# A change to a kernel

A Trainium2 kernel in raw Bass. Each change is traced through the code before it is run; then its result is given, and at the end why.

## The inputs

The reference program's inputs, by name, type and shape:

~~~text
x: float32 [4, 512, 512]
ctx_512: float32 [4, 512, 128]
L0_attn_Wq: float32 [512, 512]
L0_attn_Wk: float32 [512, 512]
L0_attn_Wv: float32 [512, 512]
L0_attn_Wo: float32 [512, 512]
L0_attn_gate: float32 [1, 16, 1, 1]
L0_xattn_Wq: float32 [128, 128]
L0_xattn_Wk: float32 [128, 128]
L0_xattn_gamma_raw: float32 []
L0_ffn_w_cls: float32 [64, 512]
L0_ffn_bias: float32 [64]
L0_ffn_w_gate_up: float32 [32, 512, 512]
L0_ffn_w_down: float32 [32, 256, 512]
L1_attn_w_q: float32 [512, 512]
L1_attn_w_k: float32 [512, 512]
L1_attn_w_v: float32 [512, 512]
L1_attn_w_o: float32 [512, 512]
L1_xattn_Wq: float32 [512, 512]
L1_xattn_Wkv_expand: float32 [1024, 128]
L1_xattn_Wout: float32 [512, 512]
L1_ffn_W1: float32 [2048, 512]
L1_ffn_W2: float32 [512, 2048]
L1_ffn_W3: float32 [2048, 512]
~~~

## The kernel

This version passes the check below. Parts that the changes do not touch are left out, as marked.

~~~python
from contextlib import ExitStack, contextmanager
from dataclasses import dataclass
import concourse.bass as bass
from concourse import mybir
ALU = mybir.AluOpType
ACT = mybir.ActivationFunctionType
AX = mybir.AxisListType
F32 = mybir.dt.float32
F32R = mybir.dt.float32r
BF16 = mybir.dt.bfloat16
I32 = mybir.dt.int32
U32 = mybir.dt.uint32
P = 128
B, S, D = 4, 512, 512
T = B * S
NT = S // P
NC = D // P
H, HD = 16, 32
HID = 2048
HC = P // HD
L = 128
# ... lines 22 to 48 left out
def constants(nc, env):
    with semaphores(nc) as take, ExitStack() as ctx:
# ... lines 51 to 69 stand in the diff
        def _(dve):
            dve.wait_ge(done, 6)
            dve.tensor_copy(env.ident_r[:], ident[:]).then_inc(copied, 1)
            dve.wait_ge(copied, 1)
def load_weights(nc, env, tag, jobs, also=None, pool_aside=None, dve_aside=None):
    stages = [(n, r) for n, (w, _, _) in enumerate(jobs) for r in range(w.shape[0] // 512)]
    with semaphores(nc) as take, ExitStack() as ctx:
        sem = lambda n: take(f"{tag}_{n}")
        raw = ctx.enter_context(nc.sbuf_tensor(f"{tag}_raw", [P, 2, NT, 512], F32))
        ps = ctx.enter_context(nc.psum_tensor(f"{tag}_ps", [P, 8, 512], F32))
        loaded = [sem(f"loaded{i}") for i in range(2)]
        turned, high_done, low_done, plain_done = sem("turned"), sem("high_done"), sem("low_done"), sem("plain_done")
        assert all(low is not None for _, _, low in jobs[:-1]) and jobs[-1][1].shape[1] <= 8
        block = ctx.enter_context(nc.Block())
        banks = []
# ... lines 85 to 128 left out
    def __init__(self, nc, sem, per, start=None):
        self.sem, self.per, self.start = sem, per, per if start is None else start
# ... lines 131 to 139 left out
def attention_layers(nc, env, tag, x_in, x_mid, x_out, wqT, wkT, wvT, woT, routed, ctx_in, cross_wq, cross_wkv, cross_wo, xs_all, got, w13T, w2_mixed, late_out):
    LAYERS = 2
    ALL = LAYERS * B
    G = ALL * NC
    QUAD, PAIRS, STACKS, KROWS = HC, 2 * NT, 3, 3 * HD
    with semaphores(nc) as take, ExitStack() as ctx:
        def sb(name, shape, dtype=F32):
            return ctx.enter_context(nc.sbuf_tensor(f"{tag}_{name}", shape, dtype))
        def sem(name):
            return take(f"{tag}_{name}")
# ... lines 150 to 242 left out
        probs = sb("probs", [P, 2, QUAD, S])
# ... lines 244 to 254 left out
        def place(*key):
            turn[key] = len(turn)
        STEPS = range(1 - NC, G + 2)
        UNITS = {(1, 1): ("o", 0), (1, 4): ("o", 1), (1, 6): ("x", 0), (2, 3): ("v", 0), (3, 3): ("v", 1)}
        def has(g):
            return 0 <= g < G
# ... lines 261 to 296 left out
        def banks(key, lo=0, hi=512):
            n = turn[key] % 3
            return ps[:, 2 * n:2 * n + 2, lo:hi]
        def bank(key, i, lo=0, hi=512, rows=P):
            return ps[0:rows, 2 * (turn[key] % 3) + i, lo:hi]
# ... lines 302 to 304 left out
        LAST = (ALL - 1, 1)
# ... lines 306 to 312 left out
        def free(key):
            return drained[turn[key] % 3]
        def wait_drained(eng, *key):
            eng.wait_ge(free(key), turn[key] // 3 + 1)
# ... lines 317 to 403 left out
            def claim(*key):
                if turn[key] >= 3:
                    pe.wait_ge(free(key), turn[key] // 3)
                return key
# ... lines 408 to 713 left out
        def _(pool):
# ... lines 715 to 726 left out
            for g in STEPS:
# ... lines 728 to 744 left out
                if g % NC == 0 and 1 <= g // NC + 1 < ALL:
# ... lines 746 to 752 stand in the diff
    with semaphores(nc) as take, ExitStack() as ctx:
        def sb(name, shape, dtype=F32):
            return ctx.enter_context(nc.sbuf_tensor(f"{tag}_{name}", shape, dtype))
        def sem(name):
            return take(f"{tag}_{name}")
        def pair(name, shape):
            return sb(f"{name}_hi", shape, F32R), sb(f"{name}_lo", shape, F32R)
        wqT, wkT, wvT, woT = pair("wq", [P, NC, D]), pair("wk", [P, NC, D]), pair("wv", [P, NC, D]), sb("wo", [P, NC, D])
# ... lines 761 to 796 left out
        part = sb("part", [P, 4, S], F32R)
        qk = sb("qk", [P, STACKS, 2, QUAD, S], F32R)
# ... lines 799 to 811 stand in the diff
        OUT_AT = {(0, PAIRS): 0, (1, 1): 1, (1, 3): 2, (1, 5): 3}
        VALUES_AT = {(2, 0): 0, (2, PAIRS): 1}
        def has(g):
            return 0 <= g < G
        def chunk(g):
            return CHUNKS[g % NC]
# ... lines 818 to 826 left out
        def linear_unit(g, s, first):
# ... lines 828 to 835 stand in the diff
# ... lines 836 to 840 left out
        def spare(m):
            return turn2 if m % 2 == 0 else turn1
# ... lines 843 to 848 stand in the diff
                    place("kq", g, s)
# ... lines 850 to 864 left out
            if g % 2 and has(g + 3):
                place("p", g + 3)
                place("p", g + 4)
            if out_unit(g, PAIRS):
# ... lines 869 to 874 stand in the diff
        def bank(key, i, lo=0, hi=512, rows=P):
            return ps[0:rows, 2 * (turn[key] % 3) + i, lo:hi]
        drained = [sem(f"drained{i}") for i in range(3)]
        stack_in, mx_in = [sem(f"stack_in{i}") for i in range(STACKS)], sem("mx_in")
        res_in, res_out, const_in = sem("res_in"), sem("res_out"), sem("const_in")
        ones_set, rows_set, gates = sem("ones_set"), sem("rows_set"), sem("gates")
        xT_ready, xT_hi, p_ready, v_ready = sem("xT_ready"), sem("xT_hi"), sem("p_ready"), sem("v_ready")
        mul1, rot1, mul2, mul3, rot2 = sem("mul1"), sem("rot1"), sem("mul2"), sem("mul3"), sem("rot2")
# ... lines 883 to 885 left out
# ... lines 886 to 891 stand in the diff
            eng.wait_ge(free(key), turn[key] // 3 + 1)
# ... lines 893 to 901 stand in the diff
# ... lines 902 to 914 left out
            for g in STEPS:
# ... lines 916 to 922 left out
                if c == 1 and b >= 1:
                    store(b - 1, 0)
# ... lines 925 to 930 stand in the diff
# ... lines 931 to 935 left out
        def _(pe):
            def claim(*key):
                if turn[key] >= 3:
                    pe.wait_ge(free(key), turn[key] // 3)
                return key
# ... lines 941 to 1036 left out
            def outputs(b, t):
                pe.wait_ge(o_done, NC * (b + 1))
                key = claim("o", b, t)
# ... lines 1040 to 1045 stand in the diff
                    if linear_unit(g, s, 3) is not None:
# ... lines 1047 to 1070 left out
                if out_unit(g, PAIRS):
# ... lines 1072 to 1077 stand in the diff
                t, w = s // 2, s % 2
# ... lines 1079 to 1084 stand in the diff
                src = turn1 if m % 2 == 0 else raw[1]
                act.wait_ge(rot1 if m % 2 == 0 else rot2, m // 2 + 1)
# ... lines 1087 to 1104 left out
            def maxima_rows(g):
                wait_drained(act, "mx", g)
# ... lines 1107 to 1115 stand in the diff
                for s in range(PAIRS):
# ... lines 1117 to 1151 left out
                    if turn_unit(g, s) is not None:
                        b = turn_unit(g, s)
# ... lines 1154 to 1159 stand in the diff
                    feature_exp(g + 3)
                if g % 2 and has(g + 3):
                    for i in range(2):
                        act.wait_ge(p_ready, g + 3 + i + 1)
# ... lines 1164 to 1169 stand in the diff
                t, w = s // 2, s % 2
# ... lines 1171 to 1174 left out
            def maxima_rows(g):
# ... lines 1176 to 1181 left out
                dve.tensor_tensor(mrow[:, 1, :], first, mrow[:, 0, :].bitcast(F32), ALU.subtract).then_inc(free(("mx", g)), 1)
            def reciprocals(g, t):
# ... lines 1184 to 1190 stand in the diff
                dve.tensor_tensor(turn1[:], raw[0][:], table(cosT, m), ALU.mult).then_inc(mul1, 1)
# ... lines 1192 to 1196 left out
            def feature(m):
                dve.wait_ge(feat_exp, m + 1)
                dve.wait_ge(feat_relu, m + 1)
# ... lines 1200 to 1206 stand in the diff
                dve.tensor_tensor(heads(spare(m)[:, 1, P:2 * P]), bank(("m", m), 1, P, P + HD).rearrange("p (o w) -> p o w", o=1).to_broadcast([P, HC, HD]), mask,
                                  ALU.mult).then_inc(free(("m", m)), 1)
# ... lines 1209 to 1215 left out
            def gate_shares():
# ... lines 1217 to 1219 left out
                for j in range(HC):
                    quarter = slice(j * HD, (j + 1) * HD)
                    dve.reciprocal(g_sig[quarter, :], gate_e[quarter, :].rearrange("p (c j) -> p j c", j=HC)[:, j, :]).then_inc(gates, 1)
                dve.wait_ge(gates, 2 + HC)
# ... lines 1224 to 1229 stand in the diff
                if g == STEPS[0] + 1:
                    gate_shares()
                for s in range(PAIRS):
# ... lines 1233 to 1236 left out
                    if g % 2 == 0 and has(g + 2):
# ... lines 1238 to 1241 left out
                        if s == 3:
# ... lines 1243 to 1248 stand in the diff
                        for t in (s - 5,) if s < 7 else (2, 3):
# ... lines 1250 to 1274 left out
        def _(pool):
            def low(m):
                pool.wait_ge(p_hi, m + 1)
                pool.tensor_tensor(part[:, 0:4:3, :], features(m)[:], part[:, 1:3, :].bitcast(F32), ALU.subtract).then_inc(p_lo, 1)
            def normalise(g):
                pool.wait_ge(rec_done, NT * (g + 1))
                pool.tensor_tensor(weighed[:, 0, :], weighed[:, 0, :], weighed[:, 1, :], ALU.mult).then_inc(norm_done, 1)
                pool.wait_ge(norm_done, g + 1)
                pool.wait_ge(l_done, g + 1)
                if g >= NC:
                    pool.wait_ge(y_ready, NT * (g // NC))
                pool.tensor_tensor(oT[:, chunk(g), :], weighed[:, 0, :], lin[:, g % LINS, :], ALU.add).then_inc(o_done, 1)
            def linear(m):
# ... lines 1288 to 1345 stand in the diff
        cin = shared_rows[:, 2].rearrange("p k (t l) -> p k t l", l=L)
        cT, qT, kT = sb("cT", [P, S]), sb("qT", [P, S]), sb("kT", [P, S])
        sim, adjacent = first_gu, sb("adjacent", [P, NT, S])
        signed = sb("signed", [P, 2, MOST, S])
        act_signs, dve_flags = sb("act_signs", [P, MOST, S], BF16), sb("dve_flags", [P, MOST, S], BF16)
        total, sign, offset, test, half, base = (sb(n, [P, 2, MOST]) for n in ("total", "sign", "offset", "test", "half", "base"))
        steps, powers = sb("steps", [P, 2, MOST, MANTISSA]), sb("powers", [P, MANTISSA])
        reached, spare, bound = sb("reached", [P, MOST]), sb("spare", [P, 3, MOST]), sb("bound", [P, MOST])
        work, top = sb("work", [P, 2, S]), sb("top", [P, NT, 8])
# ... lines 1355 to 1360 left out
        bias_sb = sb("bias", [P, E_ALL])
        iota_i, iota = sb("iota_i", [P, E_ALL], I32), sb("iota", [P, E_ALL])
        before, ones = sb("before", [P, P], BF16), sb("ones", [P, P], BF16)
# ... lines 1364 to 1370 left out
        mask = sb("mask", [P, NT, E_ROUTED], BF16)
        place = sb("place", [P, NT, E_ROUTED])
# ... lines 1373 to 1377 left out
        ps = ctx.enter_context(nc.psum_tensor(f"{tag}_ps", [P, 8, 512], F32))
# ... lines 1379 to 1389 left out
        counted_to, updated, scaled = ([sem(f"{n}{j}") for j in range(MOST)] for n in ("counted_to", "updated", "scaled"))
        pool_step, maxed, struck = sem("pool_step"), sem("maxed"), sem("struck")
        checked, bounds, tanh_done, masked, adj, adjT = (sem(n) for n in ("checked", "bounds", "tanh_done", "masked", "adj", "adjT"))
# ... lines 1393 to 1395 left out
        exp_done, route, counted, slots_done = (sem(n) for n in ("exp_done", "route", "counted", "slots_done"))
        scattered = [sem(f"scattered{i}") for i in range(2)]
        had_in, aside_in, aside_stored = sem("had_in"), [sem(f"aside_in{i}") for i in range(RAWS)], [sem(f"aside_stored{i}") for i in range(KEPT)]
        aside_ready, aside_kept = sem("aside_ready"), sem("aside_kept")
# ... lines 1400 to 1410 left out
        def asides(b):
            return range(sum(IN_BATCH[:b]), sum(IN_BATCH[:b + 1]) if b < B else ASIDES)
        def loads_until(i):
            return sum(1 for n in range(i) if n % KINDS != MIXED)
        def stores_until(i):
            return sum(1 for n in range(i) if n % KINDS != W2)
# ... lines 1417 to 1429 stand in the diff
            x_tiles, out_tiles, ctx_tiles = (ap.rearrange("(b t p) d -> b p t d", p=P, t=NT) for ap in (x_in, x_out, ctx_in))
            sp.dma_start(w_raw[:, 0, :], wq).then_inc(in_sem, 16)
# ... lines 1432 to 1498 left out
        def _(pe):
            def queries_keys(b):
# ... lines 1501 to 1508 stand in the diff
                pe.wait_ge(kept_qk, 3 * b + 1)
# ... lines 1510 to 1604 left out
        def _(act):
# ... lines 1606 to 1622 left out
            def count(b, r, j):
                i = b % 2
                if r == 0:
                    act.wait_ge(sim_copied, NT * b + j + 1)
                    if runs(j, b):
                        act.wait_ge(updated[j], runs(j, b) * sum(UPDATES))
                    src, against = sim[:, i, j, :], 0.0
                else:
                    act.wait_ge(updated[j], updates(j, b, r - 1))
                    src, against = signed[:, i, j, :], test[:, i, j:j + 1]
                if r == 1:
                    act.activation(src, sim[:, i, j, :], ACT.Copy, scale=sign[:, i, j:j + 1]).then_inc(scaled[j], 1)
                    act.wait_ge(scaled[j], runs(j, b) + 1)
                act.activation(act_signs[:, j, :], src, ACT.Sign, scale=-1.0, bias=against, accum_out=total[:, i, j:j + 1]).then_inc(counted_to[j], 1)
# ... lines 1637 to 1646 left out
            def keep_aside(n):
# ... lines 1648 to 1656 left out
                if kind == MIXED:
                    act.mul(aside_out[:, m % KEPT, :], src, HID ** -0.5).then_inc(aside_kept, 1)
# ... lines 1659 to 1667 stand in the diff
            act.wait_ge(prep_pe, 3)
            act.copy(wcT[:].rearrange("p c e -> p (c e)"), ps[:, 2, 0:NC * E_ALL]).then_inc(prep_act, 1)
# ... lines 1670 to 1672 left out
            for b in range(B):
                if b:
                    sigmoids(b - 1)
# ... lines 1676 to 1682 stand in the diff
                        keep_normed(b - 1)
# ... lines 1684 to 1702 left out
        def _(dve):
# ... lines 1704 to 1716 left out
            dve.tensor_scalar(gam[:, 2:3], gam[:, 1:2], 0.25, None, ALU.mult).then_inc(prep_dve, 1)
# ... lines 1718 to 1726 stand in the diff
                for r in range(lo, hi):
                    for t in tiles_here:
# ... lines 1729 to 1756 left out
            def blend_x(b):
# ... lines 1758 to 1767 left out
                for t in range(NT):
# ... lines 1769 to 1775 stand in the diff
                                      accum_out=reached[:, j:j + 1]).then_inc(checked, 1)
                dve.wait_ge(checked, at + n)
                dve.scalar_tensor_tensor(out=spare[:, 0, 0:n], in0=reached[:, 0:n], scalar=2.0, in1=offset[:, i, 0:n], op0=ALU.mult, op1=ALU.add
                                         ).then_inc(bounds, 1)
                dve.wait_ge(bounds, done + 1)
                dve.scalar_tensor_tensor(out=spare[:, 1, 0:n], in0=spare[:, 0, 0:n], scalar=S + 0.5, in1=steps[:, i, 0:n, MANTISSA - 1],
                                         op0=ALU.is_lt, op1=ALU.mult).then_inc(bounds, 1)
                dve.wait_ge(bounds, done + 2)
                dve.tensor_tensor(spare[:, 2, 0:n], test[:, i, 0:n], spare[:, 1, 0:n], ALU.subtract).then_inc(bounds, 1)
                dve.wait_ge(bounds, done + 3)
                dve.tensor_tensor(bound[:, 0:n], spare[:, 2, 0:n], sign[:, i, 0:n], ALU.mult).then_inc(bounds, 2)
                dve.wait_ge(bounds, done + 5)
# ... lines 1788 to 1794 stand in the diff
                    dve.scalar_tensor_tensor(out=adjacent[:, t, :], in0=adjacent[:, t, :], scalar=1.0, in1=sim[:, b % 2, t, :],
                                             op0=ALU.add, op1=ALU.mult).then_inc(adj, 1)
# ... lines 1797 to 1803 left out
            def normalize(b):
# ... lines 1805 to 1807 left out
                for t in range(NT):
# ... lines 1809 to 1815 stand in the diff
                    add_adjacency(b)
# ... lines 1817 to 1832 left out
                def step(ins, wait=True):
                    ins.then_inc(route, 1)
                    n[0] += 1
                    if wait:
                        dve.wait_ge(route, n[0])
# ... lines 1838 to 1912 left out
        def _(pool):
            n = [0]
            def step(ins):
                ins.then_inc(pool_step, 1)
                n[0] += 1
                pool.wait_ge(pool_step, n[0])
# ... lines 1919 to 1965 left out
            for b in range(B):
                sent = TESTS - LATE
                for r in range(TESTS):
                    for j in range(COUNTED[b]):
# ... lines 1970 to 1976 stand in the diff
# ... lines 1977 to 1987 left out
I_DIM = 256
def experts(nc, env, tag, slot_rows, out_rows, w_gate_up, w_down, w2T, w2_mixed, raw_gu, raw_d, shared_x, shared_rows):
    F = 2 * I_DIM // P
    G = I_DIM // P
    CT = CAP // P
    PAIRS = E_ROUTED // 2
    with semaphores(nc) as take, ExitStack() as ctx:
        def sb(name, shape, dtype=F32):
            return ctx.enter_context(nc.sbuf_tensor(f"{tag}_{name}", shape, dtype))
# ... lines 1997 to 2000 left out
        rows = sb("rows", [P, 2, CT, D])
# ... lines 2002 to 2156 left out
            def low(dst, src, hi, sig):
                dve.tensor_tensor(dst, src, hi.bitcast(F32), ALU.subtract).then_inc(sig.sem, 1)
# ... lines 2159 to 2212 left out
        def sb(name, shape, dtype=F32):
            return ctx.enter_context(nc.sbuf_tensor(f"{tag}_{name}", shape, dtype))
        def sem(name):
            return take(f"{tag}_{name}")
# ... lines 2217 to 2228 left out
        def place(*key):
            turn[key] = len(turn)
# ... lines 2231 to 2239 left out
        def chunk(k):
            return ff_chunk(first, slab, k)
        def bank(key, i):
            return ps[:, 2 * (turn[key] % 2) + i, :]
# ... lines 2244 to 2247 left out
        def free(key):
            return drained[turn[key] % 2]
# ... lines 2250 to 2294 left out
            def claim(*key):
                if turn[key] >= 2:
                    pe.wait_ge(free(key), turn[key] // 2)
                return key
# ... lines 2299 to 2435 left out
def decoder(nc, arg, out):
    env = Env()
    env.cos, env.sin = arg["cos"], arg["sin"]
    x = arg["x"].rearrange("b s d -> (b s) d")
    context = arg["ctx_512"].rearrange("b s d -> (b s) d")
    steps = [nc.dram_tensor(f"x_after_{n}", [T, D], F32).ap()
             for n in ("attn0", "graph", "experts", "attn1", "cross")]
    w13T = nc.dram_tensor("w13T", [HID, 2 * D], F32).ap()
    w2T, w2_mixed = nc.dram_tensor("w2T", [HID, D], F32).ap(), nc.dram_tensor("w2_mixed", [HID, D], F32).ap()
    slot_rows = nc.dram_tensor("slot_rows", [SLOTS, D], F32).ap()
# ... lines 2446 to 2455 stand in the diff
        with ExitStack() as moe:
            slots = moe.enter_context(nc.sbuf_tensor("slots", [P, B * NT * TOPK], I32))
            weights = moe.enter_context(nc.sbuf_tensor("weights", [P, B * NT * TOPK], F32))
            wqT, wkT, wvT = ([moe.enter_context(nc.sbuf_tensor(f"at_{n}_{part}", [P, NC, D], F32R)) for part in ("hi", "lo")] for n in ("wq", "wk", "wv"))
            woT = moe.enter_context(nc.sbuf_tensor("at_wo", [P, NC, D], F32))
            late_jobs = [(arg["L1_attn_w_q"], *wqT), (arg["L1_attn_w_k"], *wkT), (arg["L1_attn_w_v"], *wvT), (arg["L1_attn_w_o"], woT, None)]
            first = moe.enter_context(ExitStack())
            first_gu = first.enter_context(nc.sbuf_tensor("first_gu", [P, 2, NC, 2 * I_DIM], F32))
            first_d = first.enter_context(nc.sbuf_tensor("first_d", [P, 2, I_DIM // P, D], F32))
# ... lines 2465 to 2471 stand in the diff
                             arg["L1_xattn_Wkv_expand"], arg["L1_xattn_Wout"], shared_x, shared_rows, w13T, w2_mixed, late_out)
        network(nc, env, "ff", steps[4], out.rearrange("b s d -> (b s) d"), w13T, w2_mixed, shared_x, shared_rows, late_out)
# ... lines 2474 to 2488 left out
    arrays, arg = {}, {}
# ... lines 2490 to 2494 left out
        arg[name] = nc.dram_tensor(f"in_{name}_dram", a.shape, _mybir.dt.from_np(a.dtype), kind="ExternalInput").ap()
# ... lines 2496 to 2499 left out
~~~

## The check

Each version is built for the chip and then run in the instruction-level simulator with its race detector on. The run must end, and the outputs must be finite and agree with the reference within bounds. A version can fail by a data race, a semaphore race, a deadlock, NaN or inf, wrong values, a read of memory that it has not written, or a refusal by the build. The simulator fills memory that was never written with NaN and refuses most reads of bytes that still belong to an earlier tile. The race detector takes semaphore waits and drains, with what follows from them, as order. Queue order serves between TensorE's matmuls and transposes, except in the row-tile case below; on another engine it does not order a compute instruction's write after an earlier compute instruction's read, whatever the distance. It also counts as data races, when nothing orders them, two engines on one PSUM bank and 32-partition quadrant, reads included; two matmuls from different row tiles of one tiling mode into one bank and quadrant; and two Pool instructions in which different Q7 cores both read or both write the same 16 partitions, the cores being counted from each operand's start partition. A wait on an engine's compute instruction covers its earlier compute instructions. Most reads of SBUF or PSUM bytes last written under another tensor's name are refused, padding included.

## Change 1, to the kernel above

~~~diff
--- before.py
+++ after.py
@@ -51,19 +51,19 @@
         done = take("const_done")
         copied = take("const_copied")
         block = ctx.enter_context(nc.Block())
-        ident = env.ident
+        ident = ctx.enter_context(nc.sbuf_tensor("ident_raw", [P, P], F32))
         @block.gpsimd
         def _(pool):
             pool.memset(ident[:], 0.0).then_inc(done, 1)
             pool.memset(env.minus_half[:], -0.5).then_inc(done, 1)
             pool.memset(env.blockmask[:], 1.0).then_inc(done, 1)
             pool.wait_ge(done, 3)
-            mask = env.blockmask[:].rearrange("p (h w) -> p h w", w=HD + 1)
+            mask = env.blockmask[:]
             pool.affine_select(out=mask, in_=mask, compare_op=ALU.is_ge, fill=0.0, base=0,
-                               pattern=[[-HD, HC], [0, HD + 1]], channel_multiplier=1).then_inc(done, 1)
+                               pattern=[[-HD, HC]], channel_multiplier=1).then_inc(done, 1)
             pool.wait_ge(done, 4)
             pool.affine_select(out=mask, in_=mask, compare_op=ALU.is_ge, fill=0.0, base=HD - 1,
-                               pattern=[[HD, HC], [0, HD + 1]], channel_multiplier=-1).then_inc(done, 1)
+                               pattern=[[HD, HC]], channel_multiplier=-1).then_inc(done, 1)
             pool.affine_select(out=ident[:], in_=ident[:], compare_op=ALU.not_equal, fill=1.0, base=0,
                                pattern=[[-1, P]], channel_multiplier=1).then_inc(done, 1)
         @block.vector
@@ -746,7 +746,21 @@
                     rstds(g // NC + 1)
                 if g == G:
                     rstds(ALL)
-def attention_linear(nc, env, tag, x_in, x_out, wq, wk, wv, wo, gate):
+EXPONENT, MANTISSA = 8, 23
+TESTS = 1 + EXPONENT + MANTISSA
+UPDATES = [3] + [1] * (EXPONENT - 1) + [2] + [1] * MANTISSA
+GRAPH_HEADS = 4
+GRAPH_TOP = max(1, int(S * 0.3))
+GRAPH_SCALE = 1.0 / ((L // GRAPH_HEADS) ** 0.5 * GRAPH_HEADS)
+OFFSET = float(S + 1 - 2 * GRAPH_TOP)
+@dataclass
+class Search:
+    ctx_in: object
+    wq: object
+    wk: object
+    found: object
+    rows: object
+def attention_linear(nc, env, tag, x_in, x_out, wq, wk, wv, wo, gate, search):
     G = B * NC
     QUAD, PAIRS, STACKS, KROWS, LINS = HC, 2 * NT, 3, 3 * HD, 3
     CHUNKS = (0, 2, 1, 3)
@@ -799,13 +813,21 @@
         probs = sb("probs", [P, 2, QUAD, S])
         res = sb("res", [P, D])
         weighed = sb("weighed", [P, 2, S])
-        cosT, sinT = sb("cosT", [P, NC // 2, S]), sb("sinT", [P, NC // 2, S])
+        cosT, sinT = sb("cosT", [P, 1, S]), sb("sinT", [P, 1, S])
         raw = [sb(f"raw{i}", [P, 2, S]) for i in range(2)]
         turn1, turn2 = sb("turn1", [P, 2, S]), sb("turn2", [P, 2, S])
         lin = sb("lin", [P, LINS, S])
         gate_e, g_sig, g_not = sb("gate_e", [P, H]), sb("g_sig", [P, NC]), sb("g_not", [P, NC])
         ones = sb("ones", [P, HD])
         negmax, mrow = sb("negmax", [P, 2, NT * QUAD]), sb("mrow", [NT * QUAD, 2, P], F32R)
+        HALF = 2
+        signed, signs = sb("signed", [P, HALF, S]), sb("signs", [P, S], BF16)
+        small = sb("small", [P, 10, NT])
+        total, sign, offset, test, half_step, base, reached = (small[:, n] for n in range(7))
+        spare3, steps, powers = small[:, 7:10], sb("steps", [P, HALF, MANTISSA]), sb("powers", [P, MANTISSA])
+        scratch = probs[:].rearrange("p a b c -> p (a b c)")
+        graph_raw, graph_wT = scratch[:, 0:2 * L], scratch[:, 2 * L:4 * L]
+        graph_in, graph_cT, graph_qk, graph_kept = (scratch[:, n * S:(n + w) * S] for n, w in ((1, 1), (2, 1), (3, 2), (5, 2)))
         ps = ctx.enter_context(nc.psum_tensor(f"{tag}_ps", [P, 8, 512], F32))
         NUM, SUMS = 6, 7
         STEPS = range(1 - NC, G + 2)
@@ -828,8 +850,8 @@
             m = g + 1 + (s - first) // 3
             return m if g % 2 and s >= first and (s - first) % 3 == 0 and has(m) else None
         def table(which, m):
-            c = chunk(m)
-            return which[:, c:c + 1, :].to_broadcast([P, 2, S])
+            assert chunk(m) < NC // 2
+            return which[:, 0:1, :].to_broadcast([P, 2, S])
         def reciprocal_parts(g, s):
             if g % 2:
                 return (s - 2,) if 2 <= s < 2 + NT else ()
@@ -843,6 +865,19 @@
         turn = {}
         def place(*key):
             turn[key] = len(turn)
+        COUNTS = [[(r, HALF * h + j) for r in range(TESTS) for j in range(HALF)] for h in range(2)]
+        FIRST_AT = (-1, NC * 2)
+        CHECK_AT = ((7, 4), (G, 0))
+        def counts_at(g, s):
+            for h in range(2):
+                n = PAIRS * (g - FIRST_AT[h]) + s
+                if 0 <= n < len(COUNTS[h]):
+                    return [COUNTS[h][n]]
+            return []
+        def values_of(j):
+            return signed[:, j % HALF, :]
+        def updates(r):
+            return sum(UPDATES[:r + 1])
         for g in STEPS:
             for s in range(PAIRS):
                 if has(g):
@@ -869,6 +904,9 @@
                 place("o", *out_unit(g, PAIRS))
             if values_unit(g, PAIRS):
                 place("v", *values_unit(g, PAIRS))
+            if g == -2:
+                for n in range(4):
+                    place("g", n)
         def banks(key):
             n = turn[key] % 3
             return ps[:, 2 * n:2 * n + 2, :]
@@ -886,6 +924,10 @@
         qk_ready, kq_ready, mx_ready, mx_hi = sem("qk_ready"), sem("kq_ready"), sem("mx_ready"), sem("mx_hi")
         values_done, sums_done, values_out, sums_out = (sem(n) for n in ("values_done", "sums_done", "values_out", "sums_out"))
         rec_done, norm_done, o_done, y_ready = (sem(n) for n in ("rec_done", "norm_done", "o_done", "y_ready"))
+        search_in, graph_ready, kept, kept_out, kept_in = sem("search_in"), sem("graph_ready"), sem("graph_kept"), sem("kept_out"), sem("kept_in")
+        gate_in, counted = sem("gate_in"), sem("counted")
+        updated, scaled = ([sem(f"{n}{j}") for j in range(NT)] for n in ("updated", "scaled"))
+        powers_done, pool_step, checked, bounds = sem("powers_done"), sem("pool_step"), sem("checked"), sem("bounds")
         def free(key):
             return drained[turn[key] % 3]
         def wait_drained(eng, *key):
@@ -893,9 +935,18 @@
         block = ctx.enter_context(nc.Block())
         @block.sync
         def _(sp):
-            for dst, src in ((cosT, env.cos), (sinT, env.sin)):
-                sp.dma_start(dst[:], src.rearrange("(c p) s -> p c s", p=P)).then_inc(const_in, 16)
-            sp.dma_start(gate_e[:], gate.rearrange("a h b c -> (a b c h)").partition_broadcast(P)).then_inc(const_in, 16)
+            def load_tables(m):
+                if m:
+                    sp.wait_ge(const_in, 32 * (m // 2))
+                    sp.wait_ge(mul2, m // 2)
+                    sp.wait_ge(mul3, m // 2)
+                for dst, src in ((cosT, env.cos), (sinT, env.sin)):
+                    sp.dma_start(dst[:, 0, :], src[chunk(m) * P:(chunk(m) + 1) * P, :]).then_inc(const_in, 16)
+            load_tables(0)
+            sp.dma_start(gate_e[:], gate.rearrange("a h b c -> (a b c h)").partition_broadcast(P)).then_inc(gate_in, 16)
+            sp.dma_start(graph_raw[:, 0:L], search.wq).then_inc(search_in, 16)
+            sp.dma_start(graph_raw[:, L:2 * L], search.wk).then_inc(search_in, 16)
+            sp.dma_start(graph_in.rearrange("p (t l) -> p t l", l=L), search.ctx_in.rearrange("(b t p) d -> b p t d", p=P, t=NT)[0]).then_inc(search_in, 16)
             def stack(g):
                 sp.wait_ge(p_lo, g + 1)
                 if g >= STACKS:
@@ -925,6 +976,15 @@
                     load_residual(b - 1, 1)
                 if has(g + 2):
                     stack(g + 2)
+                if g == -1:
+                    sp.wait_ge(kept, 1)
+                    sp.dma_start(search.rows, graph_kept.rearrange("p (t s) -> p t s", t=HALF)).then_inc(kept_out, 16)
+                if g == FIRST_AT[1] - 1:
+                    sp.wait_ge(kept_out, 16)
+                    sp.wait_ge(checked, HALF)
+                    sp.dma_start(signed[:], search.rows).then_inc(kept_in, 16)
+                if g % 2 and g + 3 and has(g + 3):
+                    load_tables(g + 3)
                 if c == 1 and b >= 1:
                     store(b - 1, 1)
                     load_residual(b - 1, 2)
@@ -1040,6 +1100,26 @@
                 for dc in range(NC):
                     mm = pe.matmul(bank(key, 0), oT[:, dc, t * P:(t + 1) * P], woT[:, dc, :], start=dc == 0, stop=dc == NC - 1, skip_group_check=True)
                 mm.then_inc(y_ready, 1)
+            def turn_graph():
+                pe.wait_ge(search_in, 48)
+                claim("g", 0)
+                for n in range(2):
+                    pe.transpose(bank(("g", 0), 0, n * L, (n + 1) * L), graph_raw[:, n * L:(n + 1) * L], env.ident[:])
+                for t in range(NT):
+                    mm = pe.transpose(bank(("g", 0), 1, t * P, (t + 1) * P), graph_in[:, t * L:(t + 1) * L], env.ident[:])
+                mm.then_inc(graph_ready, 1)
+                wait_drained(pe, "g", 0)
+                claim("g", 1)
+                for n in range(2):
+                    mm = pe.matmul(bank(("g", 1), n), graph_wT[:, n * L:(n + 1) * L], graph_cT, start=True, stop=True)
+                mm.then_inc(graph_ready, 1)
+                wait_drained(pe, "g", 1)
+                for u in range(2):
+                    key = claim("g", 2 + u)
+                    for i in range(2):
+                        t = 2 * u + i
+                        mm = pe.matmul(bank(key, i), graph_qk[:, t * P:(t + 1) * P], graph_qk[:, S:2 * S], start=True, stop=True)
+                    mm.then_inc(graph_ready, 1)
             pe.wait_ge(ones_set, 1)
             for g in STEPS:
                 for s in range(PAIRS):
@@ -1072,6 +1152,8 @@
                     outputs(*out_unit(g, PAIRS))
                 if values_unit(g, PAIRS):
                     values(*values_unit(g, PAIRS))
+                if g == -2:
+                    turn_graph()
         @block.scalar
         def _(act):
             def exponentials(g, s):
@@ -1079,6 +1161,8 @@
                 act.wait_ge(kq_ready, PAIRS * g + s + 1)
                 if NT * g + t >= 2:
                     act.wait_ge(sums_done, NT * g + t - 1)
+                if NT * g + t == 0:
+                    act.wait_ge(kept_out, 16)
                 act.activation(probs[:, t % 2, 2 * w:2 * w + 2, :], banks(("kq", g, s)), ACT.Exp, scale=SCALE
                                ).then_inc(free(("kq", g, s)), 1)
             def high(m):
@@ -1107,9 +1191,37 @@
                 for r in range(2):
                     act.dma_start(qk[KROWS + r:KROWS + r + 1, g % STACKS, 0].rearrange("o j (t k) -> o (j t) k", k=P).bitcast(F32),
                                   mrow[:, r, :].bitcast(F32)).then_inc(mx_in, 16)
+            def keep_graph():
+                act.wait_ge(graph_ready, 1)
+                act.copy(graph_wT, bank(("g", 0), 0, 0, 2 * L))
+                act.copy(graph_cT, bank(("g", 0), 1)).then_inc(free(("g", 0)), 1)
+                act.wait_ge(graph_ready, 2)
+                act.copy(graph_qk.rearrange("p (n s) -> p n s", n=2), banks(("g", 1))).then_inc(free(("g", 1)), 1)
+                act.wait_ge(graph_ready, 3)
+                act.copy(signed[:], banks(("g", 2))).then_inc(free(("g", 2)), 1)
+                act.wait_ge(graph_ready, 4)
+                act.copy(graph_kept.rearrange("p (t s) -> p t s", t=HALF), banks(("g", 3))).then_inc(free(("g", 3)), 1)
+                act.sem_inc(kept, 1)
+            def count(r, j):
+                n = j // HALF * len(COUNTS[0]) + COUNTS[j // HALF].index((r, j))
+                if n:
+                    act.wait_ge(counted, n)
+                if r == 0:
+                    if j < HALF:
+                        wait_drained(act, "g", 2)
+                    else:
+                        act.wait_ge(kept_in, 16)
+                    against = 0.0
+                else:
+                    act.wait_ge(updated[j], updates(r - 1))
+                    against = test[:, j:j + 1]
+                if r == 1:
+                    act.activation(values_of(j), values_of(j), ACT.Copy, scale=sign[:, j:j + 1]).then_inc(scaled[j], 1)
+                    act.wait_ge(scaled[j], 1)
+                act.activation(signs[:], values_of(j), ACT.Sign, scale=-1.0, bias=against, accum_out=total[:, j:j + 1]).then_inc(counted, 1)
             for g in STEPS:
                 if g == STEPS[0] + 1:
-                    act.wait_ge(const_in, 16 * 3)
+                    act.wait_ge(gate_in, 16)
                     act.activation(gate_e[:], gate_e[:], ACT.Exp, scale=-1.0).then_inc(gates, 1)
                 if g == -1:
                     act.wait_ge(gates, 2 + 2 * HC)
@@ -1154,6 +1266,8 @@
                         for i in range(2):
                             act.wait_ge(xT_ready, 2 * b + i + 1)
                             act.copy(xnT[0][:, 2 * i:2 * i + 2, :], banks(("xT", b, i))).then_inc(xT_hi, 1)
+                    for r, j in counts_at(g, s):
+                        count(r, j)
                 if has(g + 1):
                     maxima_rows(g + 1)
                 if g % 2 == 0 and has(g + 3):
@@ -1164,6 +1278,8 @@
                         act.copy(raw[i][:], banks(("p", g + 3 + i))).then_inc(free(("p", g + 3 + i)), 1)
                 if values_unit(g, PAIRS):
                     values_copy(*values_unit(g, PAIRS))
+                if g == -2:
+                    keep_graph()
         @block.vector
         def _(dve):
             def maxima(g, s):
@@ -1184,7 +1300,7 @@
                 dve.wait_ge(sums_out, g + 1)
                 dve.reciprocal(weighed[:, 1, t * P:(t + 1) * P], weighed[:, 1, t * P:(t + 1) * P]).then_inc(rec_done, 1)
             def rotate_first(m):
-                dve.wait_ge(const_in, 16 * 3)
+                dve.wait_ge(const_in, 32 * (m // 2 + 1))
                 wait_drained(dve, "p", m + 1)
                 if m >= 1:
                     dve.wait_ge(l_done, m)
@@ -1200,7 +1316,7 @@
                 dve.scalar_tensor_tensor(out=features(m)[:], in0=raw[0][:], scalar=1.0, in1=features(m)[:],
                                          op0=ALU.min, op1=ALU.add).then_inc(feat_done, 1)
             def memory_out(m):
-                mask = env.blockmask[:].rearrange("p (h w) -> p h w", w=HD + 1)[:, :, 0:HD]
+                mask = env.blockmask[:].rearrange("p (h w) -> p h w", w=1).to_broadcast([P, HC, HD])
                 dve.wait_ge(mem_ready, m + 1)
                 heads = lambda ap: ap.rearrange("p (h w) -> p h w", w=HD)
                 dve.tensor_tensor(heads(spare(m)[:, 1, 0:P]), heads(bank(("m", m), 1, 0, P)), mask, ALU.mult).then_inc(mem_done, 1)
@@ -1224,6 +1340,22 @@
                 for j in range(HC):
                     quarter = slice(j * HD, (j + 1) * HD)
                     dve.tensor_scalar(g_not[quarter, :], g_sig[quarter, :], -1.0, 1.0, ALU.mult, ALU.add).then_inc(gates, 1)
+            def exact_bounds(h):
+                here = slice(HALF * h, HALF * (h + 1))
+                for j in range(HALF * h, HALF * (h + 1)):
+                    dve.wait_ge(updated[j], updates(TESTS - 1))
+                    if h or j:
+                        dve.wait_ge(checked, j)
+                    dve.tensor_scalar(signs[:], values_of(j), test[:, j:j + 1], 0.0, ALU.is_ge, ALU.add, accum_out=reached[:, j:j + 1]).then_inc(checked, 1)
+                dve.wait_ge(checked, HALF * (h + 1))
+                dve.scalar_tensor_tensor(out=spare3[:, 0, here], in0=reached[:, here], scalar=2.0, in1=offset[:, here], op0=ALU.mult, op1=ALU.add).then_inc(bounds, 1)
+                dve.wait_ge(bounds, 4 * h + 1)
+                dve.scalar_tensor_tensor(out=spare3[:, 1, here], in0=spare3[:, 0, here], scalar=S + 0.5, in1=steps[:, :, MANTISSA - 1],
+                                         op0=ALU.is_lt, op1=ALU.mult).then_inc(bounds, 1)
+                dve.wait_ge(bounds, 4 * h + 2)
+                dve.tensor_tensor(spare3[:, 2, here], test[:, here], spare3[:, 1, here], ALU.subtract).then_inc(bounds, 1)
+                dve.wait_ge(bounds, 4 * h + 3)
+                dve.tensor_tensor(search.found[:, here], spare3[:, 2, here], sign[:, here], ALU.mult).then_inc(bounds, 1)
             dve.memset(ones[:], 1.0).then_inc(ones_set, 1)
             for g in STEPS:
                 b, c = g // NC, g % NC
@@ -1243,6 +1375,9 @@
                             rotate_third(g + 2)
                     if g % 2 and has(g + 2) and s == 3:
                         feature(g + 2)
+                    for h in range(2):
+                        if CHECK_AT[h] == (g, s):
+                            exact_bounds(h)
                     for t in reciprocal_parts(g, s) if has(g - 1) else ():
                         reciprocals(g - 1, t)
                     if g % 2 and has(g + 1) and s >= 5:
@@ -1288,58 +1423,101 @@
                 pool.wait_ge(l_out, m + 1)
                 pool.wait_ge(l_rec, NT * (m + 1))
                 pool.tensor_tensor(lin[:, m % LINS, :], lin[:, m % LINS, :], spare(m)[:, 0, :], ALU.mult).then_inc(l_done, 1)
+            waited = [0]
+            def step(ins):
+                ins.then_inc(pool_step, 1)
+                waited[0] += 1
+                pool.wait_ge(pool_step, waited[0])
+            def update(r, j):
+                pool.wait_ge(counted, j // HALF * len(COUNTS[0]) + COUNTS[j // HALF].index((r, j)) + 1)
+                a, sg, off, c, h, e = (x[:, j:j + 1] for x in (total, sign, offset, test, half_step, base))
+                if r == 0:
+                    step(pool.tensor_scalar(h, a, OFFSET - 0.5, 0.5, ALU.is_lt, ALU.subtract))
+                    pool.tensor_scalar(sg, h, 2.0, None, ALU.mult).then_inc(updated[j], 1)
+                    pool.tensor_scalar(off, h, 2.0 * OFFSET, None, ALU.mult).then_inc(updated[j], 1)
+                    pool.memset(c, 2.0).then_inc(updated[j], 1)
+                elif r < EXPONENT:
+                    up = 2.0 ** (1 << (EXPONENT - 1 - r))
+                    step(pool.tensor_scalar(h, a, off, up - 1.0 / up, ALU.is_lt, ALU.mult))
+                    pool.tensor_scalar(c, h, 1.0 / up, c, ALU.add, ALU.mult).then_inc(updated[j], 1)
+                elif r == EXPONENT:
+                    step(pool.tensor_scalar(h, a, off, 0.5, ALU.is_lt, ALU.mult))
+                    step(pool.tensor_scalar(e, h, 0.5, c, ALU.add, ALU.mult))
+                    pool.tensor_scalar(c, e, 1.5, None, ALU.mult).then_inc(updated[j], 1)
+                    pool.tensor_scalar(steps[:, j % HALF, :], powers[:], e, None, ALU.mult).then_inc(updated[j], 1)
+                else:
+                    k, last = r - EXPONENT - 1, r == TESTS - 1
+                    step(pool.tensor_scalar(h, a, off, 1.0 if last else 0.5, ALU.is_lt, ALU.mult if last else ALU.subtract))
+                    pool.tensor_scalar(c, h, steps[:, j % HALF, k:k + 1], c, ALU.mult, ALU.add).then_inc(updated[j], 1)
+            def updates_for(g, lo, hi):
+                for s in range(lo, hi):
+                    for r, j in counts_at(g, s):
+                        update(r, j)
+            for k in range(MANTISSA):
+                pool.memset(powers[:, k:k + 1], 2.0 ** -(k + 1)).then_inc(powers_done, 1)
+            pool.wait_ge(powers_done, MANTISSA)
             pool.memset(qk[KROWS:KROWS + 2, :, 1].bitcast(F32), 1.0).then_inc(rows_set, 1)
             pool.wait_ge(rows_set, 1)
             for g in STEPS:
                 b, c = g // NC, g % NC
-                if g % 2 == 0 and has(g + 2):
-                    pool.wait_ge(mul1, g + 4)
-                    pool.tensor_tensor(turn1[:], turn1[:], turn2[:], ALU.subtract).then_inc(rot1, 1)
-                    pool.tensor_tensor(raw[1][:], raw[1][:], table(cosT, g + 2), ALU.mult).then_inc(mul3, 1)
-                    low(g + 2)
-                    pool.wait_ge(mul2, g // 2 + 2)
-                    pool.wait_ge(mul3, g // 2 + 2)
-                    pool.tensor_tensor(raw[1][:], raw[1][:], turn2[:], ALU.add).then_inc(rot2, 1)
-                if g % 2 and has(g + 2):
-                    low(g + 2)
-                if has(g - 1):
-                    normalise(g - 1)
-                if g % 2 and has(g + 1):
-                    linear(g + 1)
-                    linear(g + 2)
+                if g % 2 == 0:
+                    updates_for(g, 0, 2)
+                    if has(g + 2):
+                        pool.wait_ge(mul1, g + 4)
+                        pool.tensor_tensor(turn1[:], turn1[:], turn2[:], ALU.subtract).then_inc(rot1, 1)
+                    updates_for(g, 2, 3)
+                    if has(g + 2):
+                        pool.tensor_tensor(raw[1][:], raw[1][:], table(cosT, g + 2), ALU.mult).then_inc(mul3, 1)
+                    updates_for(g, 3, 4)
+                    if has(g + 2):
+                        low(g + 2)
+                    updates_for(g, 4, 5)
+                    if has(g + 2):
+                        pool.wait_ge(mul2, g // 2 + 2)
+                        pool.wait_ge(mul3, g // 2 + 2)
+                        pool.tensor_tensor(raw[1][:], raw[1][:], turn2[:], ALU.add).then_inc(rot2, 1)
+                    updates_for(g, 5, PAIRS)
+                    if has(g - 1):
+                        normalise(g - 1)
+                else:
+                    updates_for(g, 0, 1)
+                    if has(g + 2):
+                        low(g + 2)
+                    updates_for(g, 1, 6)
+                    if has(g - 1):
+                        normalise(g - 1)
+                    updates_for(g, 6, PAIRS)
+                    if has(g + 1):
+                        linear(g + 1)
+                        linear(g + 2)
                 if c == 0 and 1 <= b + 1 < B:
                     rstds(pool, b + 1)
 def alloc_consts(nc, env, ctx):
     def sb(name, shape, dtype=F32):
         return ctx.enter_context(nc.sbuf_tensor(name, shape, dtype))
-    env.ident, env.ident_r = sb("ident", [P, P]), sb("ident_r", [P, P], F32R)
+    env.ident_r = sb("ident_r", [P, P], F32R)
+    env.ident = env.ident_r[:].bitcast(F32)
     env.minus_half = sb("minus_half", [P, NT])
 E_ROUTED, E_ALL, TOPK = 32, 64, 8
 CAP = 256
 SLOTS = E_ROUTED * CAP
 W_SCALE, W_EPS = 1.5, 1e-20
-GRAPH_HEADS = 4
-GRAPH_TOP = max(1, int(S * 0.3))
-GRAPH_SCALE = 1.0 / ((L // GRAPH_HEADS) ** 0.5 * GRAPH_HEADS)
-def graph_and_router(nc, env, tag, x_in, x_out, ctx_in, wq, wk, gamma, w_cls, bias, slot_rows, none_row, slots, weights, w1, w3, w2, hadamard, w13T, w2T, late_jobs, first_gu, first_d, shared_x, shared_rows, w_gate_up, w_down):
+def graph_and_router(nc, env, tag, x_in, x_out, ctx_in, wq, wk, gamma, w_cls, bias, slot_rows, none_row, slots, weights, w1, w3, w2, hadamard, w13T, w2T, late_jobs, first_gu, first_d, shared_x, shared_rows, w_gate_up, w_down, found):
     with semaphores(nc) as take, ExitStack() as ctx:
         def sb(name, shape, dtype=F32):
             return ctx.enter_context(nc.sbuf_tensor(f"{tag}_{name}", shape, dtype))
         def sem(name):
             return take(f"{tag}_{name}")
-        COUNTED = (2, 2, 2, 2)
+        READY, COUNTED = (NT, 0, 0, 0), (0, 2, 2, 2)
         MOST = max(COUNTED)
-        EXPONENT, MANTISSA = 8, 23
-        TESTS = 1 + EXPONENT + MANTISSA
-        OFFSET = float(S + 1 - 2 * GRAPH_TOP)
         ROUNDS = (GRAPH_TOP - 1) // 8
         LAST = GRAPH_TOP - 1 - 8 * ROUNDS
         MASK, ROUTE_STEPS = 11, 39
         CHUNKS, KINDS = HID // P, 4
         W1, W3, W2, MIXED = range(KINDS)
         ASIDES = CHUNKS * KINDS
-        IN_BATCH = (14, 12, 12, 18)
-        ROUND_ASIDES = 12
+        IN_BATCH = (0, 18, 18, 20)
+        ROUND_ASIDES = 18
         RAWS, KEPT = 4, 3
         wqT, wkT, wcT = sb("wqT", [P, L]), sb("wkT", [P, L]), sb("wcT", [P, NC, E_ALL])
         w_raw, wc_raw = sb("w_raw", [P, 2, L]), sb("wc_raw", [E_ALL, D])
@@ -1417,13 +1595,14 @@
         loaded_kinds = [n for n in range(ASIDES) if n % KINDS != MIXED]
         def runs(j, b):
             return sum(1 for n in COUNTED[:b] if j < n)
-        UPDATES = [3] + [1] * (EXPONENT - 1) + [2] + [1] * MANTISSA
+        def struck_tiles(b):
+            return range(READY[b] + COUNTED[b], NT)
         def updates(j, b, r):
             return runs(j, b) * sum(UPDATES) + sum(UPDATES[:r + 1])
         def rounds_done(b, r):
-            return sum((NT - n) * (ROUNDS + 1) for n in COUNTED[:b]) + (NT - COUNTED[b]) * r
+            return sum(len(struck_tiles(n)) * (ROUNDS + 1) for n in range(b)) + len(struck_tiles(b)) * r
         def strikes_done(b, r):
-            return sum((NT - n) * ROUNDS for n in COUNTED[:b]) + (NT - COUNTED[b]) * r
+            return sum(len(struck_tiles(n)) * ROUNDS for n in range(b)) + len(struck_tiles(b)) * r
         block = ctx.enter_context(nc.Block())
         @block.sync
         def _(sp):
@@ -1501,8 +1680,8 @@
                 pe.wait_ge(ctx_loaded[b % 2], 16 * (b // 2 + 1))
                 if b:
                     pe.wait_ge(sim_copied, NT * b)
-                if b >= 2:
-                    pe.wait_ge(aside_kept, len(asides(b - 2)) + asides(b - 2).start)
+                if b > 2:
+                    pe.wait_ge(aside_kept, asides(b - 2).stop)
                 for t in range(NT):
                     mm = pe.transpose(ps[:, 0, t * P:(t + 1) * P], cin[:, b % 2, t, :], env.ident[:])
                 mm.then_inc(turned, 1)
@@ -1659,9 +1838,8 @@
                 else:
                     act.copy(aside_out[:, m % KEPT, :], src).then_inc(aside_kept, 1)
             def aside_of(b, r):
-                first = 18 if b else 4
-                i = r - first if b else (r - first) // 2 if (r - first) % 2 == 0 else -1
-                return asides(b)[i] if 0 <= i < (ROUND_ASIDES if b else len(asides(b))) else None
+                i = r - (TESTS - ROUND_ASIDES)
+                return asides(b)[i] if b and i >= 0 else None
             for n, w in enumerate((wqT, wkT)):
                 act.wait_ge(prep_pe, n + 1)
                 act.copy(w[:], ps[:, n, 0:P]).then_inc(prep_act, 1)
@@ -1676,7 +1854,7 @@
                 for r in range(TESTS):
                     for j in range(COUNTED[b]):
                         count(b, r, j)
-                    if r == (4 if b else 2) and b + 1 < B:
+                    if r == (4 if b else 0) and b + 1 < B:
                         keep_queries_keys(b + 1)
                         keep_similarities(b + 1)
                     if b and r == 9:
@@ -1718,9 +1896,9 @@
             dve.tensor_scalar(gam[:, 3:4], gam[:, 1:2], -1.0, 1.0, ALU.mult, ALU.add).then_inc(prep_dve, 1)
             dve.wait_ge(prep_dve, 7)
             def strike_out(b, lo, hi):
-                if b >= B:
+                if b >= B or not struck_tiles(b):
                     return
-                tiles_here = range(COUNTED[b], NT)
+                tiles_here = struck_tiles(b)
                 if lo == 0:
                     dve.wait_ge(sim_copied, NT * (b + 1))
                     carry()
@@ -1769,7 +1947,7 @@
                     dve.tensor_scalar(xo[:, t, :], xs[:, t, :], blend[:, 2, t:t + 1], blend[:, 1, t:t + 1], ALU.mult, ALU.add).then_inc(blended[0], 1)
             def exact_bounds(b):
                 n, i = COUNTED[b], b % 2
-                at, done = sum(COUNTED[:b]), 5 * b
+                at, done = sum(COUNTED[:b]), 5 * (b - 1)
                 for j in range(n):
                     dve.wait_ge(updated[j], updates(j, b, TESTS - 1))
                     dve.tensor_scalar(dve_flags[:, j, :], signed[:, i, j, :], test[:, i, j:j + 1], 0.0, ALU.is_ge, ALU.add,
@@ -1788,7 +1966,7 @@
             def adjacency(b):
                 for t in range(NT):
                     dve.wait_ge(tanh_done, NT * b + t + 1)
-                    least = bound[:, t:t + 1] if t < COUNTED[b] else top[:, t, LAST:LAST + 1]
+                    least = found[:, t:t + 1] if t < READY[b] else bound[:, t:t + 1] if t < COUNTED[b] else top[:, t, LAST:LAST + 1]
                     dve.tensor_scalar(sim[:, b % 2, t, :], sim[:, b % 2, t, :], least, gam[:, 2:3], ALU.is_ge, ALU.mult).then_inc(masked, 1)
                 for t in range(NT):
                     dve.wait_ge(masked, NT * b + t + 1)
@@ -1809,7 +1987,8 @@
                     dve.tensor_scalar(xn[:, b % 2, t, :], xo[:, t, :], mv[:, 1, t, 0:1], rstd[:, 1, t, 0:1],
                                       ALU.subtract, ALU.mult).then_inc(xn_done, 1)
             def finish(b):
-                exact_bounds(b)
+                if COUNTED[b]:
+                    exact_bounds(b)
                 adjacency(b)
                 strike_out(b + 1, 0, 2)
                 if b < B - 1:
@@ -1970,7 +2149,7 @@
                         update(b, r, j)
                     if b and r == 4:
                         rstds(b - 1, 1)
-                    if r == (26 if b else 24):
+                    if r == (26 if b else 0):
                         rstds(b, 0)
                     if b >= 2 and r in EARLY:
                         scatter(b - 2, sent, sent + EARLY[r])
@@ -2446,10 +2625,12 @@
     out_rows = nc.dram_tensor("out_rows", [SLOTS + 1, D], F32).ap()
     with ExitStack() as ctx:
         alloc_consts(nc, env, ctx)
-        with nc.sbuf_tensor("blockmask", [P, HC * (HD + 1)], F32) as env.blockmask:
+        search_rows = nc.dram_tensor("search_rows", [P, 2, S], F32).ap()
+        found = ctx.enter_context(nc.sbuf_tensor("found", [P, NT], F32))
+        with nc.sbuf_tensor("blockmask", [P, HC], F32) as env.blockmask:
             constants(nc, env)
             attention_linear(nc, env, "a0", x, steps[0], arg["L0_attn_Wq"], arg["L0_attn_Wk"], arg["L0_attn_Wv"], arg["L0_attn_Wo"],
-                             arg["L0_attn_gate"])
+                             arg["L0_attn_gate"], Search(context, arg["L0_xattn_Wq"], arg["L0_xattn_Wk"], found, search_rows))
         shared_x = ctx.enter_context(nc.sbuf_tensor("shared_x", [P, 2, NT, D], F32))
         shared_rows = ctx.enter_context(nc.sbuf_tensor("shared_rows", [P, 3, 2, D], F32))
         late_out = ctx.enter_context(semaphores(nc))("late_out")
@@ -2465,7 +2646,7 @@
             graph_and_router(nc, env, "gr", steps[0], steps[1], context, arg["L0_xattn_Wq"], arg["L0_xattn_Wk"],
                              arg["L0_xattn_gamma_raw"], arg["L0_ffn_w_cls"], arg["L0_ffn_bias"], slot_rows,
                              out_rows[SLOTS:SLOTS + 1, :], slots, weights, arg["L1_ffn_W1"], arg["L1_ffn_W3"], arg["L1_ffn_W2"],
-                             arg["hadamard"], w13T, w2T, late_jobs, first_gu, first_d, shared_x, shared_rows, arg["L0_ffn_w_gate_up"], arg["L0_ffn_w_down"])
+                             arg["hadamard"], w13T, w2T, late_jobs, first_gu, first_d, shared_x, shared_rows, arg["L0_ffn_w_gate_up"], arg["L0_ffn_w_down"], found)
             experts(nc, env, "ex", slot_rows, out_rows[0:SLOTS, :], arg["L0_ffn_w_gate_up"], arg["L0_ffn_w_down"], w2T, w2_mixed, first_gu, first_d, shared_x, shared_rows)
             first.close()
             attention_layers(nc, env, "at", steps[1], steps[3], steps[4], wqT, wkT, wvT, woT, Routed(steps[2], out_rows, slots, weights), context, arg["L1_xattn_Wq"],
~~~

### Trace

1. Hunks in order.
 - constants: `ident` becomes a local "ident_raw"; `blockmask` shrinks to [P, HC].
 - attention_linear gains `search` and the constants of the bit search.
 - cosT/sinT shrink to one chunk; `signed`, `signs`, `small`, `steps`, `powers` are new; graph scratch is carved from `probs`.
 - `COUNTS`, `FIRST_AT`, `CHECK_AT`; four PSUM turns "g" at g == -2; new semaphores.
 - SP: `load_tables`, search loads, `search.rows` store and reload. PE: `turn_graph`. ACT: `keep_graph`, `count`. DVE: `exact_bounds`. Pool: `update`, interleaved steps.
 - alloc_consts: `env.ident` is a bitcast of `ident_r`.
 - graph_and_router: READY/COUNTED and asides change; `found` feeds batch 0.

2. Constants. `done` reaches 3 by memsets, 4 by the first select, 6 by the next two; the vector copy waits for 6. With patterns [[-32, 4]] and [[32, 4]] the selects keep p-32h >= 0 and 31-p+32h >= 0, the same head blocks. `memory_out` broadcasts a width of 1 to HD. `ident_r` is written and read under one name, so the bitcast reads written bytes, and 0 and 1 are unchanged by rounding.

3. Space in attention_linear. Added per partition: signed 4096, signs 1024, small 160, steps 184, powers 92, found 16. Saved: 4096 from the tables and about 512 from blockmask. The identity still holds 512 for `ident_r` but the raw copy is released. Growth is a few hundred bytes and the full total cannot be formed.

4. Tables: can a load overwrite a chunk still in use? Rotation uses even m only, so chunk(m) is CHUNKS[0]=0 or CHUNKS[2]=1. m=0 loads first and `const_in` becomes 32. At g=-1, m=2: SP waits const_in 32, mul2 1, mul3 1. mul2 is incremented by a later DVE instruction than the first rotation's products, and mul3 by Pool, so all readers are covered. `rotate_first(2)` waits 64. At the last load, g=11, m=14, the waits are 224, 7 and 7. The Pool read follows `mul1`, which follows DVE's const_in wait. The loads are ordered.

5. PE and ACT graph turns. search_in is 48 for three DMAs, and PE waits 48. "g" turns are placed, claimed and drained at the end of g=-2, in the same position for each. Claiming ("g",3) needs ("g",0) drained, which ACT has done. `graph_wT` carries no increment, but the later `graph_cT` copy's increment covers it.

6. Scratch overlap. graph_raw and wT lie in the first 512 elements, graph_in at 512, cT at 1024, qk at 1536-2559, graph_kept at 2560-3583. `probs` has 4096 elements. Before the first Exp, ACT executes `act.wait_ge(kept_out, 16)`, and PE's reads finished before graph_ready 4. Reuse is ordered, if the store itself is ordered after its producer.

7. Is it? keep_graph ends with
`act.copy(graph_kept..., banks(("g", 3))).then_inc(free(("g", 3)), 1)` followed by `act.sem_inc(kept, 1)`. SP at g=-1 does `sp.wait_ge(kept, 1)` and then the DMA out of graph_kept. The increment rides on a separate instruction with no wait on the copy's own semaphore between. The Trainium skill's PSUM page states that semaphore operations run on the sequencer, which waits only for dispatch of earlier engine instructions, so an increment on a separate sequencer instruction is no completion signal. SP waits on no `drained` of turn ("g",3) in the printed lines. So the DMA read of graph_kept and the copy's write of it are unordered: a data race. How the builder lowers `sem_inc` is not printed, so this finding leans on that rule.

8. Counting chain, first trips. COUNTS[0] has 64 entries from g=-1 to g=6, COUNTS[1] from g=8 to g=15. count(0,0) waits drained ("g",2). count(0,1) waits counted 1. Pool update(0,0) waits counted 1 and raises updated[0] to 3. count(1,0) waits counted 2 and updated[0] 3, scales in place, waits `scaled`, then counts. Last: count(31,1) waits counted 63 and updated[1] at updates(30). No two writers of `signs` on ACT overlap.

9. `signs` is also written by DVE in exact_bounds. For j=0 DVE waits only `updated[0]` in full, which implies counted 63, namely count(31,0). count(31,1), the 64th, also writes all of `signs`. Is it ordered for h=0 at (7,4)? At (7,3) DVE runs `feature(9)` with `dve.wait_ge(feat_exp, 10)`, and ACT issues feature_exp(9) at the end of g=6, after count(31,1) at (6,7). A wait on an ACT compute instruction covers its earlier compute ones, so h=0 is ordered, given that feat_exp gains one per m.

10. The same for h=1 at (16,0). j=2 waits `updated[2]` in full, that is counted 127 (count(31,2) at (15,6)), and `checked` 2. The 128th, count(31,3) at (15,7), waits counted 127 and updated[3] at updates(30), and nothing from exact_bounds. It writes `signs[:]` on ACT while DVE writes `signs[:]` for j=2. No feature exists there: has(17) and has(18) are false, and `reciprocals` stand after the check. No printed wait orders the pair; lines 1233-1236 and 1250-1274 are left out. The later j=3 waits updated[3], too late for the j=2 write.

11. Reload: SP at g=7 waits kept_out and `checked` 2, then fills `signed`; ACT at (8,0) waits kept_in. The ACT reads of the old half precede updated[1] and hence checked 2. SP reaches this after stack(9), and load_tables(10) is needed by DVE only at g=8, so no cycle shows.

12. Pool: each `step` waits its own total; bounds go 1 to 4, then 5 to 8. `powers` are waited for before use. The operands are SBUF only, so Pool touches no PSUM.

13. Router: COUNTED (0,2,2,2), struck_tiles(0) is empty, so strike_out returns. `done = 5*(b-1)` starts at 0 for b=1. IN_BATCH sums to 0+18+18+20=56, with the remainder to b=3. `found` is written by DVE, and later read by DVE in another block.

14. Weighing: two unordered pairs stand. The store of graph_kept behind a bare `sem_inc` comes first in time, at g=-1; the `signs` pair at (15,7)/(16,0) comes later and rests on printed waits that do not reach count(31,3). Both are accesses to the same SBUF bytes with nothing ordering them. The forecast is a data race.

Verdict before the run: it fails with a data race (chance of passing: 17 in 100).

### Result

The version failed with a data race.

~~~text
RaceCondition: Single-core race (core 0)
WRITE(a0_signs) without proper synchronization with prior op WRITE(a0_signs) which is Activation instruction #472, but this WRITE is only synchronized with Activation instructions through #470.
Prior Instruction I-4484 : ACT Activation wait:S[a0_updated3]>=34 out=[dt.bfloat16@a0_signs_set:[[512, 128], [1, 512]], dt.float32@a0_small_set+3:[[40, 128], [1, 1]]] in=[dt.float32@a0_signed_set+512:[[1024, 128], [1, 512]], dt.float32@a0_small_set+15:[[40, 128], [1, 1]], -1, 0] func=ActivationFunctionType.Sign  update:S[a0_counted]++1
Current Instruction I-5392 : DVE TensorScalarPtr wait:S[a0_checked]>=2 out=[dt.bfloat16@a0_signs_set:[[512, 128], [1, 512]], dt.float32@a0_small_set+26:[[40, 128], [1, 1]]] in=[dt.float32@a0_signed_set:[[1024, 128], [1, 512]], dt.float32@a0_small_set+14:[[40, 128], [1, 1]], 0] op0=AluOpType.is_ge reverse0=False op1=AluOpType.add reverse1=False apply_transpose=False is_tensor_scalar_addr=False is_scalar_tensor_tensor=False is_tensor_tensor_scan=False negate_second_output=False  update:S[a0_checked]++1
~~~

## Trying a fix

Step 10 found it. The prior write is `count(31, 3)`, waiting `a0_updated3` at 34, `updates(30)`. The current write is `exact_bounds(1)` at j=2 (`test` at +14, `reached` at +26). Its waits reach ACT #470, and #472 is wanted. Both counts of a half must precede its first flag write.

~~~diff
--- before.py
+++ after.py
@@ -1343,4 +1343,5 @@
             def exact_bounds(h):
                 here = slice(HALF * h, HALF * (h + 1))
+                dve.wait_ge(counted, len(COUNTS[0]) * (h + 1))
                 for j in range(HALF * h, HALF * (h + 1)):
                     dve.wait_ge(updated[j], updates(TESTS - 1))
~~~

The wait asks for 64 counts in the first half and 128 in the second, so `count(31, 3)` precedes every DVE write of `signs`. The same function already needs `updated[3]` in full, which needs count 128, so no cycle is added. Increments past 64 follow `kept_in`, hence `checked` 2, hence this wait. No space is added. The unrun router, with its new aside schedule and left-out lines, is the main risk. Chance of passing: 73 in 100.

The patched version passed the check.

The run confirms that the wait closes the reported pair and that no second fault shows in the simulator; the patched version was not run on a chip. The patch cures the fault. It gives up the overlap of DVE's j=2 pass with `count(31, 3)`. For h=0 the wait adds little, since step 9 found that half ordered already. The fix text's "so `count(31, 3)` precedes every DVE write of `signs`" is true of the second half only: the writes for j=0 and j=1 follow `count(31, 1)` and come before `count(31, 3)`, which is ordered after them through `checked` 2 and `kept_in`. The bare `act.sem_inc(kept, 1)` stays, and a pass in the simulator does not settle it for a chip.

## Why change 1 failed

The rule comes from the message: a write must be synchronised with the prior write by another engine, even where the two writers work for different tiles. Before the change these lines did not exist and nothing shared `signs`. In the router the two engines write `act_signs` and `dve_flags`, separate buffers.

On a chip the results would likely be unharmed (not run): every printed use of `signs`, a new name, is as a discarded output. The accumulators go to different columns, and DVE reads `signed` half 0 while ACT reads half 1. The checker objects to scratch bytes that nothing reads.

The trace in hindsight. Step 10 decided it, with the exact pair. Step 7's "So the DMA read of graph_kept and the copy's write of it are unordered: a data race" is not borne out in the simulator: the patched version keeps `act.sem_inc(kept, 1)` and passes. Its lowering is not printed. Step 14, which ranks it first, fails with it: the reported pair is that of step 10. Step 13's "with the remainder to b=3" is false: `asides(3)` is 36 to 55, and the remaining 8 of 64 go to `asides(4)`. Step 10 noted its left-out lines; the message confirms that no wait there reaches the write.

To carry over. When two engines share a throwaway output buffer, check that every write by one is ordered before or after every write by the other, not only the writes for the tile about to be processed.
